# A change to a kernel

A Trainium2 kernel in raw Bass. Each change is traced through the code before it is run; then its result is given, and at the end why.

## The inputs

From the reference program:

~~~python
kernel_name = 'mk_gps_d1_gnn_r8_0aa927'
~~~

The reference program's inputs, by name, type and shape:

~~~text
x: float32 [6250, 256]
src: int32 [200000]
dst: int32 [200000]
L0_gnn_W: float32 [256, 256]
L0_gnn_attn_fc: float32 [4, 128]
L0_gnn_ln_gamma: float32 [256]
L0_gnn_ln_beta: float32 [256]
L0_gnn_ffn_w: float32 [256, 256]
L0_gnn_ffn_b: float32 [256]
L0_mix_Wqkv: float32 [768, 256]
L0_mix_bqkv: float32 [768]
L0_mix_Wproj: float32 [256, 256]
L0_mix_bproj: float32 [256]
L0_mix_temperature: float32 [1, 8, 1, 1]
L0_ffn_gamma: float32 [256]
L0_ffn_beta: float32 [256]
L0_ffn_Wr: float32 [256, 8]
L0_ffn_br: float32 [8]
L0_ffn_W1: float32 [8, 256, 512]
L0_ffn_b1: float32 [8, 512]
L0_ffn_W2: float32 [8, 512, 256]
L0_ffn_b2: float32 [8, 256]
~~~

## The kernel

This version passes the check below. Parts that the changes do not touch are left out, as marked.

~~~python
import math
from contextlib import ExitStack
import numpy as np
import concourse.bass as bass
from concourse import mybir
F32 = mybir.dt.float32
I32 = mybir.dt.int32
BF16 = mybir.dt.bfloat16
ALU = mybir.AluOpType
ACT = mybir.ActivationFunctionType
AX = mybir.AxisListType
P = 128
N = 6250
C = 256
E = 200000
NT = -(-N // P)
NP = NT * P
LAST = N - (NT - 1) * P
GH, GD = 4, 64
TW = C + GH
MH, MD = 8, 32
V1 = MD + 1
XD = MD + MD // 2
PAIRS = MH // 2
KVW = 2 * XD + 2 * V1
MAIN = MD // 2 * MD
TAIL = MD // 2 + MD + 1
FCH = MAIN // P
HEAD2 = 64
# ... lines 30 to 33 left out
SEQ = 11
GROUP_BITS = 9
SORTED = 1
KEYS = 1 << SEQ
LEVELS = SEQ + 7
ROWBITS = 13
KEYTOP = 0x08000000
# ... lines 41 to 46 stand in the diff
STEPS = -(-(NGR + NT - 1) // 4) * 4
LAPS = STEPS // 4
AGT = STEPS - NGR + 1
PLAN = 512
# ... lines 51 to 54 left out
BOFF = [sum(BTILES[:i]) for i in range(len(BATCHES))]
# ... lines 56 to 62 left out
SCALE = float(MD) ** 0.25
# ... lines 64 to 88 left out
class Order:
    def __init__(self, engine, sem, idle=None):
        self.engine, self.sem, self.idle, self.count = engine, sem, idle, 0
    def mark(self, instruction):
        instruction.then_inc(self.sem, 1)
        self.count = self.count + 1
    def settle(self, alone=True):
        self.engine.wait_ge(self.sem, self.count)
        if self.idle is not None and alone:
            self.engine.sem_inc(self.idle, 1)
    def then(self, instruction, alone=True):
        self.mark(instruction)
        self.settle(alone)
# ... lines 102 to 107 left out
def _build(nc, t, ctx):
    def sb(name, shape, dt=F32):
        return ctx.enter_context(nc.sbuf_tensor(name, shape, dt))
    def sem(name):
        return ctx.enter_context(nc.semaphore(name))
    def over(ap, pattern, offset=0):
        return bass.AP(ap.tensor, ap.offset + offset, [list(ap.ap[0])] + [list(x) for x in pattern])
    table = nc.dram_tensor("table", [NP, TW], F32).ap()
# ... lines 116 to 122 left out
    sorted_dram = nc.dram_tensor("sorted_dram", [P * KEYS // GE, GE], I32).ap()
    ident = sb("ident", [P, P])
    agg = sb("agg", [P, AGT, TW])
    sd_tab = sb("sd_tab", [P, NT, 2 * GH])
    row_tab = sb("row_tab", [P, NT, 2 * GH])
    planes = sb("planes", [P, AGT * 4 * GH])
    row_pl = planes[:, :].bitcast(BF16).rearrange("p (a b n) -> p a b n", a=AGT, b=4)
# ... lines 130 to 141 left out
    ones = sb("ones", [P, P])
# ... lines 143 to 155 left out
    def carve(*shape, at=None):
        size = int(np.prod(shape))
        start = used[0] if at is None else at
        if at is None:
            used[0] += size
        assert start + size <= ROOM, (start, size)
# ... lines 162 to 169 left out
    key = [carve(KEYS), carve(KEYS)]
# ... lines 171 to 183 left out
    sq = carve(2, 2 * C + MD)
# ... lines 185 to 187 left out
    whs = carve(2, TW)
# ... lines 189 to 194 left out
    assert used[0] <= PLAN_AT, used[0]
# ... lines 196 to 200 left out
    pc = carve(32)
# ... lines 202 to 207 left out
    G = carve(4, U, TW)
    Gw = carve(2, U, TW)
# ... lines 210 to 212 left out
    feat_tail = carve(2, 2, HEAD2)
    unit_in = carve(4, KVW)
    kvT = carve(MAIN + 2 * HEAD2)
    kv_tail = carve(PAIRS, HEAD2 + V1)
    ysT = carve(4 * P)
# ... lines 218 to 223 left out
    coef = carve(2)
# ... lines 225 to 237 left out
    both = carve(GT, XE)
# ... lines 239 to 264 left out
    assert used[0] - C - early_at >= 2 * GT * C
# ... lines 266 to 268 left out
    assert stage3_end <= stage4_end
# ... lines 270 to 287 left out
    pbank = [ctx.enter_context(nc.psum_tensor(f"bank{i}", [P, 512], F32)) for i in range(8)]
    weight_ps = pbank[0][:, 0:2 * U * GH].rearrange("p (a u h) -> p a u h", a=2, u=U)
    unit_ps = pbank[0][:, 64:64 + 2 * XD]
    s_const = sem("s_const")
# ... lines 292 to 297 stand in the diff
    stats_done = sem("stats_done")
    xn_done = sem("xn_done")
    rs_done = sem("rs_done")
# ... lines 301 to 307 left out
    qkn_done = sem("qkn_done")
    st_out = [sem(f"st_out{i}") for i in range(2)]
    vord_s = sem("vector_order")
    aord_s = sem("scalar_order")
    pord_s = sem("pool_order")
    s_sorted = sem("s_sorted")
# ... lines 314 to 369 left out
    s_zero = sem("s_zero")
# ... lines 371 to 408 left out
    comb_done = sem("comb_done")
    out_done = [sem(f"out_done{i}") for i in range(4)]
    kv_parts = sem("kv_parts")
# ... lines 412 to 418 stand in the diff
    due_parts = {name: [[] for _ in range(TILES)] for name in SKEW}
    for name, skew in SKEW.items():
        for b, begins in BEGIN.items():
            todo = [(BOFF[b] + at + skew[part], part < 6, g, part) for g, at in zip(range(*BATCHES[b + 1]), begins) for part in skew]
# ... lines 423 to 441 left out
    def alone(engine, s, value):
        engine.wait_ge(s, value)
        engine.sem_inc(idle, 1)
# ... lines 445 to 453 stand in the diff
            sp.dma_start(table[rows, :], whs[:, a.slot, :]).then_inc(st_out[a.slot], 16)
            sp.wait_ge(qkn_done, a.n + 1)
            sp.dma_start(q_dram[rows, :], qs[:, a.slot, :]).then_inc(st_out[a.slot], 16)
            sp.dma_start(kv_dram[rows, :, :], kvs[:, a.slot, :, :]).then_inc(st_out[a.slot], 16)
# ... lines 458 to 465 left out
        sp.wait_ge(s_sorted, 1)
        sp.dma_start(sorted_dram.rearrange("(p g) e -> p (g e)", p=P), key[SORTED][:, :].bitcast(I32)).then_inc(s_sorted_out, 16)
# ... lines 468 to 476 left out
        for i in range(2):
            sp.wait_ge(st_out[i], 48 * ((NT + 1 - i) // 2))
# ... lines 479 to 496 left out
        early = [(dst[:, :, :], t[name].rearrange("(c p) n -> p c n", p=P), s_w4) for dst, name in ((ffw, "ffn_w"), (wr, "Wr"))]
        early += [(dst[:, :], t[name].partition_broadcast(P), s_w4)
                  for dst, name in ((ff_b, "ffn_b"), (b_proj, "bproj"))]
        early += [(dst[:, :], t[name].rearrange("(c p) -> p c", p=P), s_w4) for dst, name in ((gn_g, "ln_gamma"), (gn_b, "ln_beta"), (gm, "gamma"), (bt, "beta"))]
        early += [(br[0:XE, :], t["br"].rearrange("(n a) -> n a", a=1), s_w4)]
        early += [(w2[:, e, :, :], t["W2"][e].rearrange("(c p) n -> p c n", p=P), s_w4e) for e in range(XE)]
        for pair in range(PAIRS):
# ... lines 504 to 514 left out
            for dst, src, loaded in early[pair::PAIRS]:
                sp.dma_start(dst, src, allow_slow_non_contiguous=True).then_inc(loaded, 16)
# ... lines 517 to 538 left out
        def load_residual(g):
# ... lines 540 to 543 left out
            dst = own(g, g_b)
            sp.dma_start(dst[:, 0:GT - 1, :], t["x"][g * TOK:g * TOK + full, :].rearrange("(a p) n -> p a n", p=P)).then_inc(x4_loaded[g % 2], 16)
            rest = P if g < NG - 1 else LAST
            sp.dma_start(dst[0:rest, GT - 1, :], t["x"][g * TOK + full:g * TOK + full + rest, :]).then_inc(x4_loaded[g % 2], 16)
# ... lines 548 to 616 left out
    def _(pool):
        o = Order(pool, pord_s, idle)
        o.mark(pool.memset(ident[:], 0.0))
        o.settle()
        o.mark(pool.affine_select(out=ident[:], in_=ident[:], compare_op=ALU.not_equal, fill=1.0, base=0,
                                  pattern=[[-1, P]], channel_multiplier=1))
        o.mark(pool.memset(ones[:], 1.0))
        o.mark(pool.memset(last_row[:], 1.0))
        o.settle()
# ... lines 626 to 631 left out
        o.settle()
# ... lines 633 to 645 left out
        o.settle()
        pool.sem_inc(s_const, 2)
        n = 0
        for dst, src in (
# ... lines 650 to 656 left out
        ):
            pool.dma_start(dst, src).then_inc(s_w, 16)
# ... lines 659 to 663 left out
        for h in range(GH):
            for part, col in ((1, h), (0, GH + h)):
                pool.dma_start(a_blk[GD * (h % 2):GD * (h % 2) + GD, h // 2, col:col + 1],
# ... lines 667 to 669 left out
        o.then(pool.tensor_scalar(fac[:, 0:MH], fac[:, 0:MH], SCALE * SCALE, None, ALU.mult))
        o.then(pool.memset(fac[:, MH:2 * MH], SCALE))
        def norms(a, lo=0):
            s = a.slot
            if lo == 0:
                alone(pool, sums_done, a.n + 1)
            else:
                pool.wait_ge(stats_done, a.n + 3)
                o.then(pool.tensor_tensor(rsum[:, s, lo:NORMS], spread[:, s, :], sq[:, s, 2 * C + 1:2 * C + 2], ALU.add))
            o.then(pool.tensor_scalar(rsum[:, s, lo:NORMS], rsum[:, s, lo:NORMS], 1e-24, None, ALU.max), alone=False)
            o.then(pool.tensor_tensor(rpow[:, s, lo:NORMS], rsum[:, s, lo:NORMS], half[:, lo:NORMS], ALU.pow), alone=False)
            if lo == 0:
# ... lines 682 to 689 left out
            norms(At(i, 0, 2))
            norms(At(i, 1, 2))
        o.count = base + 2 * PER * (NT // 2 - 1)
        for n in range(NT - 3, NT):
# ... lines 694 to 707 stand in the diff
            pool.tensor_copy(ixbuf[:, k.slot, :].bitcast(I32), col_step[:, bass.ds(k.n, 1), :].rearrange("p a u -> p (a u)")).then_inc(idx_ready, 1)
        def gather(k):
            if k.after(4):
                free = pool.value_load(first_step[0:1, bass.ds(k.n - 3, 1)], min_val=1, max_val=STEPS)
# ... lines 712 to 715 left out
            alone(pool, idx_ready, k.n + 1)
# ... lines 717 to 722 left out
        def report(k):
            pool.wait_ge(gathered[k.slot], 16 * U * (k.lap + 1))
            pool.sem_inc(landed, 1)
# ... lines 726 to 755 left out
        def prepare(g, part):
            if part == 0:
                powers(g, 0)
            if part == 2:
                pool.wait_ge(mix_loaded[g % 2], 16 * (g // 2 + 1))
                mix = own(g, g_c)
                pool.tensor_tensor(mix[:, :, :], mix[:, :, :], b_proj[:, :].unsqueeze(1).to_broadcast([P, GT, C]), ALU.add).then_inc(mix_biased, 1)
            if part == 3:
                powers(g, 1)
            if part == 8:
                b = tiles_of[g * GT]
                pool.wait_ge(routed, g + 1)
                for i in range(GT * g, GT * (g + 1)):
                    for k in range(2):
                        pool.indirect_dma_start(xs_dram[b], bass.IndirectOffsetOnAxis(ap=slots[:, k, i:i + 1].bitcast(I32), axis=0),
                                                agg[:, i, 0:C], None).then_inc(scattered, 16)
# ... lines 772 to 795 left out
                else:
                    prepare(g, part)
            for i in due_rows[n]:
                gather_rows(i)
# ... lines 800 to 805 stand in the diff
            if a.after(2):
                act.wait_ge(xn_done, a.n - 1)
            if a.fixed() and a.n == NT - 1:
                act.dma_start(xb[0:LAST, a.slot % 2, :], t["x"][(NT - 1) * P:N, :]).then_inc(x_loaded[a.slot % 2], 16)
            else:
                act.dma_start(xb[:, a.slot % 2, :], t["x"][bass.ds(a.n * P, P), :]).then_inc(x_loaded[a.slot % 2], 16)
        def stats(a):
# ... lines 813 to 816 left out
            o.then(act.activation(junk[:, 0, :], xb[:, s, :], ACT.Copy, scale=-1.0 / (ROOT * C), accum_out=nmean[:, s, :]))
            act.activation(junk[:, 1, :], xb[:, s, :], ACT.Square, scale=1.0 / ROOT, bias=nmean[:, s, :], accum_out=spread[:, s, :]).then_inc(stats_done, 1)
        def apply(a):
# ... lines 820 to 823 left out
            act.activation(xn[:, s, :], xb[:, s, :], ACT.Identity, scale=rpow[:, s, 2 * MH:NORMS], bias=nbias[:, s, :]).then_inc(xn_done, 1)
        def copy_xt(a):
# ... lines 826 to 829 left out
            act.activation(xnT[:, s, :, :].rearrange("p c n -> p (c n)"), pbank[0][:, 0:2 * P], ACT.Copy).then_inc(xt_copied, 1)
        def squares(a):
# ... lines 832 to 835 left out
            act.activation(sq[:, s, 0:C], qk_bank(a)[:, 0:C], ACT.Square, scale=SCALE)
            act.activation(sq[:, s, C:2 * C], qk_bank(a)[:, C:2 * C], ACT.Square).then_inc(sq_done, 1)
        def scaled(a, part):
            s = a.slot % 2
            if part == 0:
                act.wait_ge(rs_done, a.n + 3)
                if a.after(2):
                    act.wait_ge(st_out[s], 48 * a.pair)
            for h in range(MH):
                out = qs[:, s, h * XD:h * XD + MD] if part == 0 else kvs[:, s, h // 2, (h % 2) * XD:(h % 2) * XD + MD]
                j = part * MH + h
                ins = act.activation(out, qk_bank(a)[:, j * MD:(j + 1) * MD], ACT.Copy, scale=rfac[:, s, j:j + 1])
            o.mark(ins)
            if part == 1:
                o.settle()
                x = XD - MD
                q2 = qs[:, s, :].rearrange("p (h d) -> p h d", d=XD)
                act.activation(q2[:, :, MD:XD], q2[:, :, 0:x], ACT.Copy)
                act.activation(over(kvs[:, s, 0, :], [[KVW, PAIRS], [XD, 2], [1, x]], MD),
                               over(kvs[:, s, 0, :], [[KVW, PAIRS], [XD, 2], [1, x]]), ACT.Copy).then_inc(qkn_done, 1)
        def copy_proj(a):
            s = a.slot % 2
            act.wait_ge(proj_made, a.n + 1)
            if a.after(2):
                act.wait_ge(st_out[s], 48 * a.pair)
            act.activation(kvs[:, s, :, 2 * XD:KVW], pbank[4 + s][:, 0:MH * V1].rearrange("p (a e) -> p a e", a=PAIRS), ACT.Copy)
            act.activation(whs[:, s, :], pbank[6 + s][:, 0:TW], ACT.Copy)
            act.activation(sd_tab[:, bass.ds(a.n, 1), :].rearrange("p a n -> p (a n)"), pbank[6 + s][:, C:WIDTH1], ACT.Copy).then_inc(proj_copied, 1)
        def tile1(a):
# ... lines 865 to 873 left out
            if a.after(1):
                scaled(a + -1, 1)
            copy_proj(a)
# ... lines 877 to 883 stand in the diff
        stats(At(0, 1, 6))
        apply(At(0, 0, 6))
        load_x(At(0, 2, 6))
# ... lines 887 to 902 left out
        def copy_oht(k):
# ... lines 904 to 906 left out
            i = act.value_load(istep[0:1, bass.ds(k.n, 1)], min_val=0, max_val=AGT - 1)
            o.mark(act.activation(rowt[:, s, :], row_pl[:, bass.ds(i, 1), :, :].rearrange("p a b n -> p (a b n)"), ACT.Copy))
            act.wait_ge(row_in[s], 16 * (k.lap + 1))
            o.mark(act.activation(away[:, s % 2, :], rows_b[:, s, :], ACT.Abs, bias=minus_p[:, 0:1]))
            o.settle()
            act.sem_inc(rows_taken, 1)
            act.activation(OHT[:, s, :, :].rearrange("p u n -> p (u n)"), away[:, s % 2, :], ACT.Relu, scale=-1.0, bias=ones[:, 0:1]).then_inc(oht_done, 1)
        def exps(k):
# ... lines 915 to 919 left out
            act.activation(Gw[:, k.slot % 2, :, C:TW], e, ACT.Exp).then_inc(den_done, 1)
        def copy_unit(unit, s, loads):
# ... lines 922 to 924 left out
            act.activation(unit_ps[:, :], unit_in[:, s, 0:2 * XD], ACT.Copy).then_inc(unit_copied, 1)
# ... lines 926 to 946 left out
        def lap(i, mode="", q=None, unit=None):
            for s in range(4):
                k = At(i, s, 4)
                if unit is not None:
# ... lines 951 to 959 left out
        def copy_yt():
            act.activation(yT[:, :, :].rearrange("p c n -> p (c n)"), pbank[6][:, 0:2 * P], ACT.Copy).then_inc(yt_copied, 1)
        def copy_yst(q):
            act.wait_ge(y_made, 4 * q + 4)
            for p0 in (0, 64):
                o.mark(act.activation(ysT[p0:p0 + V1, :], pbank[7][p0:p0 + V1, :], ACT.Copy))
            o.settle()
            act.sem_inc(yst_copied, 1)
        def copy_mix(q):
# ... lines 969 to 971 left out
            act.activation(mixo[:, :], pbank[6][:, 0:C], ACT.Copy).then_inc(mix_copied, 1)
        def q_part(q, s):
            first = isinstance(q, int) and q == 0
            for j in range(3):
# ... lines 976 to 979 left out
                lo, w = 4 * j, min(4, 2 * FCH + 1 - 4 * j)
                act.activation(featT[:, s % 2, lo:lo + w, :].rearrange("p c n -> p (c n)"),
                               pbank[3 + j][:, 0:w * P], ACT.Copy).then_inc(ft_copied, 1)
# ... lines 983 to 992 left out
        for pair in range(PAIRS):
# ... lines 994 to 1004 left out
            o.mark(act.activation(kvT[:, 0:512], pbank[5][:, :], ACT.Copy))
            for p0 in (MAIN, MAIN + HEAD2):
                o.mark(act.activation(kvT[:, p0:p0 + HEAD2], pbank[6][:, 0:HEAD2], ACT.Copy))
            o.settle()
            act.sem_inc(kvt_copied, 1)
# ... lines 1010 to 1027 left out
        act.sem_inc(s_act3_end, 1)
# ... lines 1029 to 1031 left out
        def copy_transposed(g, ph):
            for j in range(4):
                act.wait_ge(tr_made, turn(g, ph) * 4 + j + 1)
                for c in range(2):
                    w = min(2, GT - 2 * j)
                    o.mark(act.activation(xT[:, c, 2 * j * P:(2 * j + w) * P], pbank[j % 2][:, c * 2 * P:(c * 2 + w) * P], ACT.Copy))
                o.settle()
                act.sem_inc(tr_copied, 1)
        def copy_logits(g):
# ... lines 1041 to 1044 left out
            o.settle()
            act.sem_inc(log_copied, 1)
# ... lines 1047 to 1055 left out
        def copy_tile(n):
# ... lines 1057 to 1059 left out
            act.activation(xT_t[:, n % 2, :, :].rearrange("p c n -> p (c n)"), pbank[3][:, 0:2 * P], ACT.Copy).then_inc(xt_copied4, 1)
# ... lines 1061 to 1073 left out
        def take_w1(n):
# ... lines 1075 to 1079 left out
            act.activation(w1_t[:, n % 2, :], w1[:, bass.ds(e, 1), :].rearrange("p a n -> p (a n)"), ACT.Copy).then_inc(w1_taken, 1)
# ... lines 1081 to 1085 left out
        for e in range(XE):
            for kc in range(2):
                part = w1[:, e, kc * HID:(kc + 1) * HID]
                o.mark(act.activation(part, part, ACT.Copy, scale=gm[:, kc:kc + 1]))
        o.settle()
# ... lines 1091 to 1101 left out
                load_tile(n + 3)
            hidden(n)
            if n + 2 < TILES:
                take_w1(n + 2)
# ... lines 1106 to 1115 stand in the diff
        neg3 = neg_big[:, :].rearrange("p (u n) -> p u n", u=U)
# ... lines 1117 to 1123 stand in the diff
        dve.wait_ge(s_const, 2)
        o.mark(dve.memset(pc[:, 0:1], 1.0))
        o.settle()
        for j in range(7):
            o.then(dve.tensor_scalar(flipi[:, 0:1], flip[:, 0:1].bitcast(I32), j, 1, ALU.logical_shift_right, ALU.bitwise_and))
            o.then(dve.tensor_copy(pc[:, 10:11], flipi[:, 0:1]))
            o.then(dve.tensor_scalar(pc[:, 1 + j:2 + j], pc[:, 10:11], -2.0, 1.0, ALU.mult, ALU.add))
# ... lines 1131 to 1137 stand in the diff
        o.then(dve.tensor_tensor(k0, k0, k1, ALU.bitwise_or))
        turns = [0]
        def sum_squares():
            turns[0] += 1
            while due_sums and due_sums[0][0] <= turns[0]:
                a = due_sums.pop(0)[1]
                s = a % 2
                dve.wait_ge(sq_done, a + 1)
                if a + 2 < NT:
                    dve.wait_ge(stats_done, a + 3)
# ... lines 1148 to 1168 stand in the diff
        def swap32():
            nonlocal cur
            o.mark(dve.transpose(key[1 - cur][:, :], key[cur][:, :]))
            sum_squares()
# ... lines 1173 to 1205 stand in the diff
        o.then(dve.tensor_reduce(lows[:, 0, :], key[SORTED][:, :].rearrange("p (g e) -> p g e", g=per_row), AX.X, ALU.min))
        o.then(dve.tensor_scalar(lows[:, 1, :].bitcast(I32), lows[:, 0, :].bitcast(I32), ROWBITS + 7, 63, ALU.logical_shift_right, ALU.bitwise_and))
        o.then(dve.tensor_copy(lows[:, 0, :], lows[:, 1, :].bitcast(I32)))
        o.then(dve.tensor_tensor(lows[:, 0, :], lows[:, 0, :], lows[:, 2, :], ALU.add))
        spots = planf[:, 0, 0, :].rearrange("p (q g) -> p q g", g=per_row)
        o.then(dve.tensor_tensor(spots, ident[:, :].unsqueeze(2).to_broadcast([P, P, per_row]),
                                 lows[:, 0, :].unsqueeze(1).to_broadcast([P, P, per_row]), ALU.mult))
        dve.sem_inc(s_firsts_b, 1)
# ... lines 1214 to 1216 left out
        dve.sem_inc(s_dmax, 1)
# ... lines 1218 to 1221 left out
        for b in range(4):
            o.then(dve.tensor_scalar(junk2[:, :], start_b[:, :], dsp[:, b:b + 1], None, ALU.is_le, ALU.add, accum_out=pc[:, b:b + 1]))
        o.then(dve.tensor_scalar(pc[:, 0:4], pc[:, 0:4], -1.0, None, ALU.add))
        o.then(dve.tensor_copy(pidx[:, :], pc[:, 0:4]))
        o.mark(dve.tensor_scalar(picks[:, :, 64], pc[:, 0:4], 1.0, None, ALU.add))
        o.then(dve.tensor_scalar(lows[:, 1, :].bitcast(I32), pidx[:, :], 3, None, ALU.bitwise_and))
        o.mark(dve.tensor_copy(picks[:, :, 32], lows[:, 1, :].bitcast(I32)))
        o.then(dve.tensor_tensor(pc[:, 4:8], dsp[:, 0:4], pc[:, 0:4], ALU.subtract))
        o.then(dve.tensor_scalar(pc[:, 8:12], pc[:, 4:8], float(P), None, ALU.mult))
        o.then(dve.tensor_scalar(picks[:, :, 0], pc[:, 4:8], float(AGT - 1), None, ALU.min))
        dve.sem_inc(s_pidx, 1)
        cols = planf[:, 0, :, :].rearrange("p b e -> p (b e)")
        ki0 = key[0][:, :].bitcast(I32)
        o.then(dve.tensor_scalar(ki0, key[SORTED][:, :].bitcast(I32), (1 << ROWBITS) - 1, None, ALU.bitwise_and))
        o.then(dve.tensor_copy(cols, ki0))
        dve.sem_inc(s_pint, 1)
        def steps_from(part):
            for b in range(4):
                n = 4 * part + b
                dve.wait_ge(s_pT, n + 1 + part)
                src = pbank[n % 4][:, :].rearrange("p (u k) -> p k u", u=U)
                dst = (row_step if part else col_step)[:, :, :].rearrange("p (k b) u -> p b k u", b=4)[:, b, :, :]
                dve.tensor_copy(dst, src).then_inc(s_pTc, 1)
# ... lines 1245 to 1248 left out
        o.then(dve.tensor_tensor(sh, sd_tab[:, :, GH:2 * GH], dmax[:].unsqueeze(1).to_broadcast([P, NT, GH]), ALU.add))
# ... lines 1250 to 1253 left out
        o.then(dve.tensor_copy(rest, rs2))
        for j in range(3):
            o.then(dve.tensor_copy(pb, rest))
            o.mark(dve.tensor_copy(row_pl[:, 0:NT, j + 1, 0:GH], pb[:, :, 0:GH]))
# ... lines 1258 to 1264 stand in the diff
        pk = plan[:, :, :].rearrange("p b e -> p (b e)").bitcast(I32)
        o.then(dve.tensor_scalar(pk, pk, ROWBITS, (1 << ROWBITS) - 1, ALU.logical_shift_right, ALU.bitwise_and))
        for b in range(4):
            o.mark(dve.tensor_scalar(planf[:, 1, b, :], plan[:, b, :].bitcast(I32), pc[:, 8 + b:9 + b], None, ALU.subtract))
        o.settle()
        dve.sem_inc(s_pint, 1)
        dve.tensor_copy(rows_b[:, :, :], planf[:, 1, :, :]).then_inc(s_rows, 1)
        dve.wait_ge(s_pTc, 5)
# ... lines 1273 to 1295 stand in the diff
        dve.sem_inc(s_plan, 1)
        dve.sem_inc(s_rowtab, 1)
        def one_hot(k):
            s = k.slot
            if k.after(4):
                dve.wait_ge(agg_made, k.n - 3)
            dve.tensor_tensor(OH[:, s, :, :], iota_f[:].unsqueeze(1).to_broadcast([P, U, P]),
                              row_step[:, bass.ds(k.n, 1), :].rearrange("p a u -> p (a u)").unsqueeze(2).to_broadcast([P, U, P]),
                              ALU.is_equal).then_inc(oh_done, 1)
        def ahead(k):
            word = dve.value_load(words[:, bass.ds(k.n, 1)], min_val=0, max_val=(AGT - 1) * PLAN + PLAN - 1)
            need = word & (PLAN - 1)
            tile = nc.s_assert_within(word >> int(math.log2(PLAN)), 0, AGT - 1, skip_runtime_bounds_check_because="the word itself is checked")
            return need, (need + 3) & 3, tile
        def scores(k, slot, need):
# ... lines 1311 to 1319 left out
            o.then(dve.tensor_tensor(z, ps[:, :, 0:GH], G[:, bass.ds(slot, 1), :, C:TW].rearrange("p a u n -> p (a u) n"), ALU.add))
# ... lines 1321 to 1323 left out
        def weigh(k, slot):
            h = k.slot % 2
            dve.wait_ge(w_done, k.n + 1)
            over_h = weight_ps[:, h, :, :].unsqueeze(3).to_broadcast([P, U, GH, GD])
            dve.tensor_tensor(Gw[:, h, :, 0:C].rearrange("p u (h d) -> p u h d", h=GH),
                              G[:, bass.ds(slot, 1), :, 0:C].rearrange("p a u (h d) -> p (a u) h d", h=GH), over_h, ALU.mult).then_inc(gw_done, 1)
        def add(k, i):
            dve.wait_ge(agg_made, k.n + 1)
            if k.after(1):
                alone(dve, agg_added, k.n)
            row = agg[:, bass.ds(i, 1), :].rearrange("p a n -> p (a n)")
            dve.tensor_tensor(row, row, pbank[1 + k.slot % 2][:, 0:TW], ALU.add).then_inc(agg_added, 1)
        def features(unit, s, used):
            dve.wait_ge(unit_copied, unit + 1)
            used()
            f, ft = feat[:, s % 2, :, :], feat_tail[:, s % 2, :, :]
            x, y = unit_in[:, s, :], unit_ps[:, :]
            h = MD // 2
            dve.tensor_tensor(f.rearrange("p h (d i) -> p h d i", i=MD), over(y, [[XD, 2], [0, h], [1, MD]]),
                              over(x, [[XD, 2], [1, h], [1, MD]]), ALU.mult).then_inc(feat_done, 1)
            dve.tensor_tensor(ft[:, :, 0:h], over(y, [[XD, 2], [1, h]]), over(x, [[XD, 2], [1, h]], h), ALU.mult).then_inc(feat_done, 1)
            dve.tensor_copy(ft[:, :, h:h + MD], over(y, [[XD, 2], [1, MD]])).then_inc(feat_done, 1)
# ... lines 1346 to 1360 left out
        def normalise_y(q):
            dve.wait_ge(untr_made, q + 1)
            y3 = over(pbank[6][:, :], [[64, MH], [1, V1]])
# ... lines 1364 to 1366 left out
            o.then(dve.tensor_tensor(ysb[:, :].rearrange("p (h d) -> p h d", h=MH), y3[:, :, 1:V1],
                                     yrec[:, :].unsqueeze(2).to_broadcast([P, MH, MD]), ALU.mult))
            dve.sem_inc(y_done, 1)
        def lap(i, extra=None):
            slot = dve.snap(slot_reg, min_val=0, max_val=3)
            for s in range(4):
# ... lines 1373 to 1375 left out
                if extra is not None:
# ... lines 1377 to 1396 left out
        for pair in range(PAIRS):
# ... lines 1398 to 1406 left out
            for half_ in range(2):
                dve.wait_ge(kvc_made, 2 * pair + half_ + 1)
                if half_ == 0:
                    for c in range(FCH):
                        src = over(pbank[7][:, :], [[HEAD2, 2], [1, V1]], c * P)
                        o.mark(dve.tensor_scalar(kvm[:, 2 * pair:2 * pair + 2, c, :], src, coef[:, 0:1] if c == 0 else 1.0 / N, None, ALU.mult))
                else:
                    for p0 in (0, HEAD2):
                        o.mark(dve.tensor_scalar(kv_tail[p0:p0 + TAIL, pair, p0:p0 + V1], pbank[7][p0:p0 + TAIL, p0:p0 + V1], coef[p0:p0 + TAIL, 1:2], None, ALU.mult))
                o.settle()
                dve.sem_inc(kvc_copied, 1)
# ... lines 1418 to 1432 left out
        add(At(LAPS - 1, 3, 4), AGT - 1)
        dve.wait_ge(agg_added, STEPS)
        o.then(dve.tensor_reduce(dmax[:], zmax[:].rearrange("p u h -> p h u"), AX.X, ALU.max))
        dve.sem_inc(s_edges_end, 1)
# ... lines 1437 to 1439 left out
        def variance(g, src, scale, shift):
            m = mv[:, g % 2, :, :]
            for j in range(GT):
                o.mark(dve.bn_stats(st[:, j, :], src[:, j, :]))
            o.settle()
            for j in range(GT):
                o.mark(dve.bn_aggr(m[:, j, :], st[:, j, :]))
            o.settle()
            o.then(dve.tensor_scalar(m[:, :, 1], m[:, :, 1], scale, shift, ALU.mult, ALU.add))
            dve.sem_inc(var_ready, 1)
        def norm(g, ph, src, dst):
            dve.wait_ge(rstd_ready, turn(g, ph) + 1)
            for j in range(GT):
                o.mark(dve.tensor_scalar(dst[:, j, :], src[:, j, :], mv[:, g % 2, j, 0:1], rs[:, g % 2, j:j + 1], ALU.subtract, ALU.mult))
            o.settle()
        L, eq, r1, m1, r2, m2, tmp, w = (rt[:, j, :, :] for j in range(8))
        def top(values, chosen, best):
            o.then(dve.tensor_reduce(best[:, :, 0], values, AX.X, ALU.max))
            o.then(dve.tensor_tensor(eq, values, best[:, :, 0:1].to_broadcast([P, GT, XE]), ALU.is_equal))
            o.then(dve.tensor_tensor(eq, eq, dsp[:, 32:40].unsqueeze(1).to_broadcast([P, GT, XE]), ALU.mult))
            o.then(dve.tensor_reduce(best[:, :, 1], eq, AX.X, ALU.max))
            o.then(dve.tensor_tensor(chosen, eq, best[:, :, 1:2].to_broadcast([P, GT, XE]), ALU.is_equal))
        def prepare(g, part):
            tiles = slice(g * GT, (g + 1) * GT)
            xg = agg[:, tiles, 0:C]
            gb, gc = own(g, g_b), own(g, g_c)
            if part == 0:
                for hh in range(GH):
                    o.mark(dve.tensor_tensor(xg[:, :, hh * GD:(hh + 1) * GD], xg[:, :, hh * GD:(hh + 1) * GD],
                                             den[:, tiles, hh:hh + 1].to_broadcast([P, GT, GD]), ALU.mult))
                o.settle()
# ... lines 1471 to 1473 left out
            if part == 1:
                norm(g, 0, xg, gc)
                dve.sem_inc(tr_ready, 1)
            if part == 3:
# ... lines 1478 to 1485 left out
                dve.sem_inc(x1_ready, 1)
                variance(g, gb, 1.0 + LN_EPS, LN_EPS * LN_EPS)
            if part == 4:
                xn2 = agg[:, tiles, 0:C]
                norm(g, 1, gb, xn2)
                dve.sem_inc(tr_ready, 1)
            if part == 6:
# ... lines 1493 to 1501 left out
                o.settle()
                if g == NG - 1:
                    o.mark(dve.tensor_scalar(ma[:, GT - 1, :], ma[:, GT - 1, :], edge[:, 3:4], None, ALU.mult))
                    o.mark(dve.tensor_scalar(mb[:, GT - 1, :], mb[:, GT - 1, :], edge[:, 3:4], None, ALU.mult))
                    o.settle()
                o.then(dve.tensor_tensor(both[:, :, :], ma, mb, ALU.add))
                dve.sem_inc(mask_ready, 1)
                o.then(dve.tensor_tensor(w[:, :, 0], r2[:, :, 0], r1[:, :, 0], ALU.subtract))
                dve.sem_inc(rexp_ask, 1)
# ... lines 1511 to 1515 left out
            if part == 8:
# ... lines 1517 to 1521 left out
                while d < GT:
                    o.mark(dve.tensor_tensor(vb[:, d:GT, :], va[:, d:GT, :], va[:, 0:GT - d, :], ALU.add))
                    o.mark(dve.tensor_copy(vb[:, 0:d, :], va[:, 0:d, :]))
                    o.settle()
# ... lines 1526 to 1529 left out
                o.then(dve.tensor_tensor(slot[:, :, :], slot[:, :, :], seg_end[:, :].unsqueeze(1).to_broadcast([P, GT, XE]), ALU.add))
# ... lines 1531 to 1540 left out
                o.settle()
                dve.sem_inc(routed, 1)
# ... lines 1543 to 1545 left out
        def make_list(b):
# ... lines 1547 to 1557 left out
            while d < XE:
                o.mark(dve.tensor_tensor(eb_[:, d:XE], ea[:, d:XE], ea[:, 0:XE - d], ALU.add))
                o.mark(dve.tensor_copy(eb_[:, 0:d], ea[:, 0:d]))
                o.settle()
# ... lines 1562 to 1564 left out
            here = slice(BOFF[b], BOFF[b] + n)
            shape = [1, n, XE - 1]
            behind, moved = past[0:1, 0, 0:n * (XE - 1)].rearrange("p (a e) -> p a e", e=XE - 1), past[0:1, 1, 0:n * (XE - 1)].rearrange("p (a e) -> p a e", e=XE - 1)
            o.then(dve.tensor_tensor(behind, jrow[0:1, 0:n].unsqueeze(2).to_broadcast(shape), ea[0:1, 0:XE - 1].unsqueeze(1).to_broadcast(shape), ALU.is_ge))
            o.mark(dve.tensor_reduce(jacc[0:1, 0, 0:n], behind, AX.X, ALU.add))
            o.then(dve.tensor_tensor(moved, behind, step[0:1, 0:XE - 1].unsqueeze(1).to_broadcast(shape), ALU.mult))
            o.mark(dve.tensor_copy(tile_e[0:1, here].bitcast(I32), jacc[0:1, 0, 0:n]))
# ... lines 1572 to 1574 left out
            o.then(dve.tensor_copy(tile_r[0:1, here].bitcast(I32), jacc[0:1, 0, 0:n]))
            dve.sem_inc(listed, 1)
# ... lines 1577 to 1581 left out
            for k in range(2):
                chosen = mask[:, k, 0:nt * XE].rearrange("p (a e) -> p a e", e=XE)
                o.then(dve.tensor_tensor(picked[:, 0:nt, :], chosen, few[:, 7, :].unsqueeze(1).to_broadcast([P, nt, XE]), ALU.mult))
# ... lines 1585 to 1587 left out
            dve.sem_inc(placed, 1)
# ... lines 1589 to 1603 left out
        o.mark(dve.tensor_copy(gn_bb[:, :, :], gn_b[:, :].unsqueeze(2).to_broadcast([P, 2, P])))
        o.settle()
        dve.sem_inc(s_fold, 1)
# ... lines 1607 to 1614 left out
        o.settle()
        dve.sem_inc(s_fold, 1)
# ... lines 1617 to 1620 left out
        o.then(dve.tensor_tensor(den[:, :, :], mxs[:].unsqueeze(1).to_broadcast([P, NT, GH]), row_tab[:, :, GH:2 * GH], ALU.subtract))
        dve.sem_inc(eps_ask, 1)
# ... lines 1623 to 1648 left out
    def _(pe):
        pe.wait_ge(s_const, 2)
# ... lines 1651 to 1664 left out
        def project(a):
            s = a.slot % 2
            pe.wait_ge(xt_copied, a.n + 1)
            if a.after(3):
                pe.wait_ge(qkn_done, a.n - 2)
# ... lines 1670 to 1696 left out
        pe.matmul(pbank[0][:, 0:NGR], ones[:, :], planf[:, 0, 0, 0:NGR], start=True, stop=True).then_inc(s_firsts_b, 1)
        pe.wait_ge(qkn_done, NT)
# ... lines 1699 to 1746 left out
        def kv_turn(pair):
# ... lines 1748 to 1754 left out
            pe.transpose(pbank[7][:, 0:P], kvT[:, MAIN:MAIN + 2 * HEAD2], ident[:]).then_inc(kvc_made, 1)
        def ft_part(q, s):
            first = isinstance(q, int) and q == 0
            pe.wait_ge(feat_done, 3 * (NT * PAIRS + 4 * q + s + 1))
            for j in range(3):
# ... lines 1760 to 1762 left out
                for x in range(4 if j < 2 else 1):
                    src = feat[:, s % 2, j, x * P:(x + 1) * P] if j < 2 else feat_tail[:, s % 2, :, :].rearrange("p h n -> p (h n)")
# ... lines 1765 to 1833 left out
        pe.sem_inc(s_pe3_end, 1)
# ... lines 1835 to 1837 left out
        def transposes(g, ph):
            pe.wait_ge(tr_ready, turn(g, ph) + 1)
            for j in range(4):
# ... lines 1841 to 1843 left out
                for jj in range(min(2, GT - 2 * j)):
                    for c in range(2):
                        src = agg[:, g * GT + 2 * j + jj, c * P:(c + 1) * P] if ph else own(g, g_c)[:, 2 * j + jj, c * P:(c + 1) * P]
                        ins = pe.transpose(pbank[j % 2][:, (2 * c + jj) * P:(2 * c + jj + 1) * P], src, ident[:])
                ins.then_inc(tr_made, 1)
        def prepare(g, part):
# ... lines 1850 to 1880 left out
            if part == 8:
                pe.wait_ge(mask_ready, g + 1)
                src = both[:, :, :].rearrange("p a e -> p (a e)")
                pe.matmul(pbank[2][:, 64:64 + GT * XE], tri[:, :], src, start=True, stop=True, skip_group_check=True)
                pe.matmul(pbank[2][:, 128:128 + GT * XE], ones[:, :], src, start=True, stop=True, skip_group_check=True).then_inc(rank_made, 1)
# ... lines 1886 to 1966 left out
~~~

## The check

Each version is built for the chip and then run in the instruction-level simulator with its race detector on. The run must end, and the outputs must be finite and agree with the reference within bounds. A version can fail by a data race, a semaphore race, a deadlock, NaN or inf, wrong values, a read of memory that it has not written, or a refusal by the build. The simulator fills memory that was never written with NaN and refuses most reads of bytes that still belong to an earlier tile. The race detector takes semaphore waits and drains, with what follows from them, as order. Queue order serves between TensorE's matmuls and transposes, except in the row-tile case below; on another engine it does not order a compute instruction's write after an earlier compute instruction's read, whatever the distance. It also counts as data races, when nothing orders them, two engines on one PSUM bank and 32-partition quadrant, reads included; two matmuls from different row tiles of one tiling mode into one bank and quadrant; and two Pool instructions in which different Q7 cores both read or both write the same 16 partitions, the cores being counted from each operand's start partition. A wait on an engine's compute instruction covers its earlier compute instructions. Most reads of SBUF or PSUM bytes last written under another tensor's name are refused, padding included.

## Change 1, to the kernel above

~~~diff
--- before.py
+++ after.py
@@ -41,6 +41,7 @@
 PADKEY = KEYTOP | ((1 << ROWBITS) - 1) << ROWBITS
 EP = 125
 EF = E // EP
+FULL = 96
 U = 4
 GE = U * P
 NGR = -(-E // GE)
@@ -292,6 +293,7 @@
     s_w = sem("s_w")
     s_edges_in = sem("s_edges_in")
     s_vconst = sem("s_vconst")
+    s_agg = sem("s_agg")
     s_prep = sem("s_prep")
     s_prep_done = sem("s_prep_done")
     x_loaded = [sem(f"x_loaded{i}") for i in range(2)]
@@ -412,7 +414,7 @@
     KL = -(-NT // 4)
     LAPS_K = PAIRS * KL
     assert NT % 4 == 1 and LAPS_K + NT < LAPS - 1
-    due_sums = [(12 + a * 160 // NT, a) for a in range(NT)]
+    due_sums = [(16 + a * 150 // NT, a) for a in range(NT)]
     SKEW = {"dve": {0: 0, 1: 1, 3: 4, 4: 6, 6: 9, 7: 10, 8: 11}, "act": {2: 3, 5: 8, 7: 10}, "pe": {2: 3, 3: 4, 5: 8, 6: 9, 8: 10},
             "pool": {0: 0, 2: 4, 3: 5, 8: 11}, "sp": {1: 1, 2: 4, 3: 7, 5: 8}}
     BEGIN = {0: (0, 9, 18), 1: (0, 10)}
@@ -445,9 +447,11 @@
     block = ctx.enter_context(nc.Block())
     @block.sync
     def _(sp):
+        edges = [t[name].rearrange("(p f) -> p f", p=EP) for name in ("src", "dst")]
+        sp.dma_start(key[0][0:FULL, 0:EF].bitcast(I32), edges[0][0:FULL, :]).then_inc(s_edges_in, 16)
+        sp.dma_start(key[1][0:EP, 0:EF].bitcast(I32), edges[1][:, :]).then_inc(s_edges_in, 16)
         sp.wait_ge(s_vconst, 1)
-        sp.dma_start(key[0][0:EP, 0:EF].bitcast(I32), t["src"].rearrange("(p f) -> p f", p=EP)).then_inc(s_edges_in, 16)
-        sp.dma_start(key[1][0:EP, 0:EF].bitcast(I32), t["dst"].rearrange("(p f) -> p f", p=EP)).then_inc(s_edges_in, 16)
+        sp.dma_start(key[0][FULL:EP, 0:EF].bitcast(I32), edges[0][FULL:EP, :]).then_inc(s_edges_in, 16)
         def store_tile(a):
             rows = bass.ds(a.n * P, P)
             sp.wait_ge(proj_copied, a.n + 1)
@@ -694,14 +698,30 @@
             norms(At(n // 2, n % 2, 2))
         pool.wait_ge(s_dmax, 1)
         pool.partition_all_reduce(dmax[:], mxs[:], P, bass.bass_isa.ReduceOp.max).then_inc(s_dmax_all, 1)
+        pool.wait_ge(qkn_done, NT)
+        for i in range(2):
+            pool.wait_ge(st_out[i], 48 * ((NT + 1 - i) // 2))
+        pool.wait_ge(s_sorted, 1)
+        h = MD // 2
+        o.mark(pool.memset(feat_tail[:, :, :, 0:TAIL - 1], 0.0))
+        o.mark(pool.memset(feat_tail[:, :, :, TAIL - 1:TAIL], 1.0))
+        o.mark(pool.memset(feat_tail[:, :, :, TAIL:HEAD2], 0.0))
+        o.mark(pool.memset(kv_tail[:, :, :], 0.0))
+        o.mark(pool.memset(ysT[:, :], 0.0))
+        o.then(pool.memset(coef[:, 0:1], 1.0 / N), alone=False)
+        o.then(pool.memset(coef[0:MD, 0:1], 0.5 / N), alone=False)
+        for p0 in (0, HEAD2):
+            o.then(pool.memset(coef[p0 + MD:p0 + HEAD2, 1:2], SCALE ** 4 / N), alone=False)
+            o.then(pool.memset(coef[p0 + MD:p0 + MD + h, 1:2], SCALE ** 2 / N), alone=False)
+            o.then(pool.memset(coef[p0:p0 + MD, 1:2], SCALE ** 2 / N), alone=False)
+            o.then(pool.memset(coef[p0:p0 + h, 1:2], 1.0 / N), alone=False)
+        pool.sem_inc(s_zero, 1)
         pool.wait_ge(s_sorted_out, 16)
         pool.wait_ge(s_pidx, 1)
         for b in range(4):
             pool.indirect_dma_start(plan[:, b, :].bitcast(I32), None, sorted_dram,
                                     bass.IndirectOffsetOnAxis(ap=pidx[:, b:b + 1], axis=0)).then_inc(s_pgather, 16)
         pool.wait_ge(s_pTc, 4)
-        for i in range(2):
-            pool.wait_ge(st_out[i], 48 * ((NT + 1 - i) // 2))
         def take_index(k):
             if k.after(4):
                 alone(pool, gathered[k.slot], 16 * U * k.lap)
@@ -800,6 +820,8 @@
     @block.scalar
     def _(act):
         o = Order(act, aord_s)
+        act.wait_ge(s_const, 2)
+        act.activation(agg[:, :, :].rearrange("p a n -> p (a n)"), ones[:, 0:1].to_broadcast([P, AGT * TW]), ACT.Copy, scale=0.0).then_inc(s_agg, 1)
         act.wait_ge(s_prep, 1)
         act.activation(w_h[:, :, C:WIDTH1], pbank[7][:, 0:4 * GH].rearrange("p (c n) -> p c n", c=2), ACT.Copy).then_inc(s_prep_done, 1)
         def load_x(a):
@@ -877,7 +899,6 @@
             if a.inside(NT - 3):
                 stats(a + 3)
         PER = 3
-        act.wait_ge(s_const, 2)
         load_x(At(0, 0, 6))
         load_x(At(0, 1, 6))
         stats(At(0, 0, 6))
@@ -1106,10 +1127,10 @@
     @block.vector
     def _(dve):
         o = Order(dve, vord_s)
-        o.mark(dve.memset(key[0][:, :].bitcast(I32), PADKEY))
-        o.mark(dve.memset(key[1][:, :].bitcast(I32), 0))
+        o.mark(dve.memset(key[0][FULL:P, 0:EF].bitcast(I32), PADKEY))
         o.settle()
         dve.sem_inc(s_vconst, 1)
+        o.mark(dve.memset(key[0][:, EF:KEYS].bitcast(I32), PADKEY))
         o.mark(dve.memset(row_pl[:, :, :, :], 0.0))
         o.mark(dve.memset(ones_b[:], 1.0))
         o.mark(dve.memset(zero_b[:], 0.0))
@@ -1117,7 +1138,6 @@
         o.mark(dve.memset(neg3[:, :, 0:GH], -BIG))
         o.mark(dve.memset(neg3[:, :, GH:4 * 2 * GH], 0.0))
         o.mark(dve.memset(zmax[:], -3e38))
-        o.mark(dve.memset(agg[:], 0.0))
         o.mark(dve.memset(picks[:, :, :], 0.0))
         o.settle()
         o.mark(dve.memset(row_pl[:, :, 0, 0:GH], BIG))
@@ -1131,7 +1151,10 @@
         o.mark(dve.memset(pc[:, 8:9], 1.0))
         o.settle()
         o.then(dve.tensor_tensor(pc[:, 16:24], pc[:, 1:9], pc[:, 0:8], ALU.mult))
-        dve.wait_ge(s_edges_in, 32)
+        for negated, col in ((24, 7), (25, 22), (26, 0)):
+            o.mark(dve.tensor_scalar(pc[:, negated:negated + 1], pc[:, col:col + 1], -1.0, None, ALU.mult))
+        o.settle()
+        dve.wait_ge(s_edges_in, 48)
         k0 = key[0][0:EP, 0:EF].bitcast(I32)
         k1 = key[1][0:EP, 0:EF].bitcast(I32)
         o.then(dve.tensor_scalar(k0, k0, ROWBITS, KEYTOP, ALU.logical_shift_left, ALU.bitwise_or))
@@ -1148,21 +1171,25 @@
                 dve.wait_ge(rs_done, a + 1)
                 dve.tensor_reduce(rsum[:, s, :], sq[:, s, :].rearrange("p (h d) -> p h d", d=MD), AX.X, ALU.add).then_inc(sums_done, 1)
         cur = 0
-        def compare(bit, updown):
+        def compare(bit):
             nonlocal cur
             a, b = key[cur][:, :], key[1 - cur][:, :]
             d = 1 << bit
-            if updown is None:
-                pat = [[2 * d, KEYS // (2 * d)], [1, d]]
-                runs = [(0, pat, False)]
-            else:
-                blk = 1 << updown
-                pat = [[2 * blk, KEYS // (2 * blk)], [2 * d, blk // (2 * d)], [1, d]]
-                runs = [(0, pat, False), (blk, pat, True)]
-            for off, pat, down in runs:
-                lo, hi = over(a, pat, off), over(a, pat, off + d)
-                o.mark(dve.tensor_tensor(over(b, pat, off), lo, hi, ALU.max if down else ALU.min))
-                o.mark(dve.tensor_tensor(over(b, pat, off + d), lo, hi, ALU.min if down else ALU.max))
+            pat = [[2 * d, KEYS // (2 * d)], [1, d]]
+            lo, hi = over(a, pat), over(a, pat, d)
+            o.mark(dve.tensor_tensor(over(b, pat), lo, hi, ALU.min))
+            o.mark(dve.tensor_tensor(over(b, pat, d), lo, hi, ALU.max))
+            sum_squares()
+            o.settle()
+            cur = 1 - cur
+        def mirror(m):
+            nonlocal cur
+            a, b = key[cur][:, :], key[1 - cur][:, :]
+            blk, d = 1 << m, 1 << (m - 1)
+            up, back = [[blk, KEYS // blk], [1, d]], [[blk, KEYS // blk], [-1, d]]
+            lo, hi = over(a, up), over(a, back, blk - 1)
+            o.mark(dve.tensor_tensor(over(b, up), lo, hi, ALU.min))
+            o.mark(dve.tensor_tensor(over(b, back, blk - 1), lo, hi, ALU.max))
             sum_squares()
             o.settle()
             cur = 1 - cur
@@ -1173,33 +1200,35 @@
             o.settle()
             cur = 1 - cur
         for m in range(1, SEQ):
-            for bit in range(m - 1, -1, -1):
-                compare(bit, m)
+            mirror(m)
+            for bit in range(m - 2, -1, -1):
+                compare(bit)
         for m in range(SEQ, LEVELS + 1):
-            if m == 17 or m == 18:
-                dst = 0
+            across = range(m - SEQ - 1, 4, -1)
+            if across:
+                sign = {17: [(7, 24)], 18: [(0, 26), (22, 25)]}[m]
+                for bit, (here, there) in zip(across, sign):
+                    w = 32 << (bit - 5)
+                    a, b = key[cur][:, :], key[1 - cur][:, :]
+                    for p0 in range(0, P, w):
+                        p1 = p0 ^ w
+                        o.mark(dve.tensor_scalar(b[p0:p0 + w, :], a[p1:p1 + w, :], pc[p1:p1 + w, there:there + 1], None, ALU.mult))
+                    o.settle()
+                    o.then(dve.scalar_tensor_tensor(a, a, pc[:, here:here + 1], b, ALU.mult, ALU.min))
+                o.then(dve.tensor_scalar(key[0][:, :], key[cur][:, :], pc[:, 6:7], None, ALU.mult))
+                cur = 0
             else:
-                dst = 1 - cur
-            o.then(dve.tensor_scalar(key[dst][:, :], key[cur][:, :], pc[:, 16 + m - SEQ:17 + m - SEQ], None, ALU.mult))
-            cur = dst
-            for bit in range(m - SEQ - 1, 4, -1):
-                assert cur == 0
-                w = 32 << (bit - 5)
-                for p0 in range(0, P, w):
-                    p1 = p0 ^ w
-                    o.mark(dve.tensor_copy(key[1][p0:p0 + w, :], key[0][p1:p1 + w, :]))
-                o.settle()
-                for p0 in range(0, P, w):
-                    op = ALU.max if p0 & w else ALU.min
-                    o.mark(dve.tensor_tensor(key[0][p0:p0 + w, :], key[0][p0:p0 + w, :], key[1][p0:p0 + w, :], op))
-                o.settle()
+                o.then(dve.tensor_scalar(key[1 - cur][:, :], key[cur][:, :], pc[:, 16 + m - SEQ:17 + m - SEQ], None, ALU.mult))
+                cur = 1 - cur
             if m > SEQ:
                 swap32()
                 for bit in range(min(m - SEQ - 1, 4), -1, -1):
-                    compare(bit, None)
+                    compare(bit)
                 swap32()
-            for bit in range(SEQ - 1, (GROUP_BITS if m == LEVELS else 0) - 1, -1):
-                compare(bit, None)
+            if m == SEQ:
+                mirror(m)
+            for bit in range(SEQ - 2 if m == SEQ else SEQ - 1, (GROUP_BITS if m == LEVELS else 0) - 1, -1):
+                compare(bit)
         assert cur == SORTED and not due_sums
         dve.sem_inc(s_sorted, 1)
         per_row = KEYS // GE
@@ -1258,7 +1287,8 @@
             o.mark(dve.tensor_copy(row_pl[:, 0:NT, j, GH:2 * GH], pb[:, :, GH:2 * GH]))
             o.then(dve.tensor_copy(part, pb))
             o.then(dve.tensor_tensor(rest, rest, part, ALU.subtract))
-        steps_from(0)
+            if j == 0:
+                steps_from(0)
         dve.wait_ge(s_pT, 5)
         dve.tensor_copy(tables[0:65, :].rearrange("p (k b) -> p b k", b=4), pbank[4][0:65, :].rearrange("p (b k) -> p b k", b=4)).then_inc(s_pTc, 1)
         dve.wait_ge(s_pgather, 64)
@@ -1273,23 +1303,11 @@
         o.then(dve.tensor_copy(words[:, 0:PLAN - 1], gneed[:, 1:PLAN]))
         o.then(dve.scalar_tensor_tensor(words[:, 1:PLAN - 1], istep[:, 0:PLAN - 2], float(PLAN), words[:, 1:PLAN - 1], ALU.mult, ALU.add))
         dve.wait_ge(qkn_done, NT)
+        dve.wait_ge(s_agg, 1)
         for i in range(2):
             dve.wait_ge(st_out[i], 48 * ((NT + 1 - i) // 2))
-        o.mark(dve.memset(coef[:, 0:1], 1.0 / N))
-        h = MD // 2
-        for p0 in (0, HEAD2):
-            o.mark(dve.memset(coef[p0 + MD:p0 + HEAD2, 1:2], SCALE ** 4 / N))
-            o.mark(dve.memset(coef[p0:p0 + MD, 1:2], SCALE ** 2 / N))
-        o.mark(dve.memset(feat_tail[:, :, :, :], 0.0))
-        o.mark(dve.memset(kv_tail[:, :, :], 0.0))
         o.mark(dve.memset(zeros[:, :], 0.0))
-        o.mark(dve.memset(ysT[:, :], 0.0))
-        o.settle()
-        o.mark(dve.memset(coef[0:MD, 0:1], 0.5 / N))
-        for p0 in (0, HEAD2):
-            o.mark(dve.memset(coef[p0 + MD:p0 + MD + h, 1:2], SCALE ** 2 / N))
-            o.mark(dve.memset(coef[p0:p0 + h, 1:2], 1.0 / N))
-        o.mark(dve.memset(feat_tail[:, :, :, TAIL - 1:TAIL], 1.0))
+        dve.wait_ge(s_zero, 1)
         steps_from(1)
         dve.wait_ge(s_pTc, 9)
         o.settle()
~~~

### Trace

1. Hunks in order.
- FULL=96 is added, and so is semaphore s_agg.
- due_sums becomes 16 + a*150//NT.
- SP loads src rows 0:96 and all of dst before `sp.wait_ge(s_vconst, 1)`, and src rows 96:125 after it.
- Pool gains waits and memsets of feat_tail, kv_tail, ysT and coef, plus `pool.sem_inc(s_zero, 1)`. Its st_out waits move up.
- ScalarE zeroes agg and increments s_agg. Its s_const wait moves up.
- VectorE: smaller key memsets, no agg memset, pc columns 24 to 26, and an s_edges_in wait of 48.
- New `mirror`, plain `compare`, and a fused cross-partition stage.
- `steps_from(0)` moves into the j loop.
- VectorE's coef/tail memsets go, replaced by waits on s_agg and s_zero.

2. Are all bytes of key[0] written once, in order? EF=1600, KEYS=2048. Rows 0:96 cols 0:1600 come by DMA. Rows 96:128 come by memset (start 96, 32 rows), and rows 96:125 are then overwritten by the DMA behind s_vconst, whose increment follows `o.settle()`. Cols 1600:2048 are memset under a mark, and the settle after picks covers it. Rows 125:128 keep PADKEY. The three DMAs total 48, the waited value, so no partial sum can satisfy the wait.

3. key[1] is no longer zeroed. It is read at k1 = [0:125, 0:1600], exactly what the DMA writes. The next access to key[1] is the output of mirror(1): even columns by `up` and odd by `back` at offset 1, 1024 each, so the whole row is written before any read.

4. Mirror indices. For m=1, blk=2, d=1 it pairs 0 with 1. For m=5, blk=32, d=16 it pairs j with 31-j over 64 blocks. For m=11, blk=2048, d=1024 there is one block, with the last pair 1023 and 1024. The offset blk-1 minus d-1 stays at least d, so the two outputs are disjoint and in range. Operands start on partition 0 and the step is -1.

5. Does mirror still sort when odd rows were multiplied by -1 at m=11? Both halves are then descending. A followed by reversed B is descending then ascending, which is bitonic, so min/max still splits it and each half stays bitonic. The compares on bits 9..0 finish it. For m<11 the halves ascend. Sound.

6. Signs at m=17. After m=16 the rows hold pc6·x. b[p] = -pc7·a[p1], with pc6[p1] = -pc6[p] (bit 5 flipped, taking flip as the partition index; its fill is left out). Hence b = pc7·pc6·x'. `scalar_tensor_tensor` gives min(pc7·pc6·x, pc7·pc6·x'), that is pc6 times min or max in the pc7 domain. The multiply by pc[:, 6:7] restores it. The scalar is sliced at p1, like its tensor.

7. Signs at m=18. For bit 6, w=64, there=26 is -1: b = -a[p1] = pc7[p]·x', and the min gives pc7 times min/max. For bit 5, here=22 = pc7·pc6 and there=25 = -pc22: a·pc22 = pc6·x and b = pc6·x'. Times pc6, the domain is 1, ascending. The old path ended with pc23 = pc8·pc7 = pc7, the same domain. Columns 24 to 26 lie inside carve(32), and their sources are settled by `o.then` before the new marks.

8. Order inside that stage. The copies read key[cur] and write key[1-cur], `o.settle()` follows, and the in-place combine is an `o.then`. The next bit's write of b comes after that settle. Both SBUF tensor inputs of the combine start at partition 0, so the two-quadrant hang does not apply.

9. Does cur end at SORTED=1? The 55 flips for m=1..10 give 1. m=11: multiply 0, 11 turns 1. m=12: 0, then 14 turns leave 0. m=13: 1, 15 turns 0. m=14: 1, 16 turns 1. m=15: 0, 17 turns 1. m=16: 0, 18 turns 0. m=17: set to 0, 18 turns 0. m=18: 0, then 2+5+2=9 turns give 1. The assert holds.

10. due_sums. The last is 16 + 7200//49 = 162. Turns are 66 + 98 + 9 = 173, so the list empties and `not due_sums` holds.

11. agg on ScalarE: AGT=50, so 13000 elements, below the 64K limit. `ones` is memset by Pool and settled before `pool.sem_inc(s_const, 2)`, which ScalarE waits on. 1.0·0.0 gives 0. VectorE's first `add` comes after `dve.wait_ge(s_agg, 1)`. That activation precedes the s_prep wait, so nothing circular arises.

12. coef values: rows 32:64 get SCALE^4, 32:48 SCALE^2, 0:32 SCALE^2, 0:16 1/N, repeated at +64, matching the removed block. The starts are 0, 32, 64 and 96. A write starting at 32 runs on cores counted from zero while the full-height one used cores 2 and 3, a cross-core overlap. Each is an `o.then`, so a completion wait stands between them. feat_tail is split 0:48, 48:49 and 49:64, disjoint, with the same cores.

13. Can Pool deadlock? It waits for qkn_done 49, which needs its own norms (already issued), sums from the sort (162 of 173), and ScalarE. st_out totals are 48·25 and 48·24, SP's full counts. None needs s_zero. VectorE waits for s_pgather 64 before s_zero, and Pool increments s_zero before it gathers without waiting for anything later from VectorE. The dropped st_out wait still precedes the table gathers.

14. Do the earlier Pool memsets overwrite live data? key[1] is still being read for sorted_dram and key[0] still takes ki0. G (4160) and Gw (2080) are carved before feat_tail, against the keys' 4096 columns. If both stages start near the arena's front, feat_tail lies past the keys. The reset of used[0] and the carves at 171 to 183 are left out, as are the places of lows and junk2. The stage-1 buffers (sq, qs, kvs, whs) are closed by the qkn_done and st_out waits, and the sort itself by s_dmax.

15. Is s_zero used elsewhere? It was declared already, and no printed line increments or waits on it. A 16-step DMA use in a left-out line would mix with this 1. The printed lines show none.

16. `steps_from(0)` after j=0: its s_pT waits follow from s_pint, already incremented. It marks nothing on the Order, and the plain copies signal s_pTc. Earlier release of Pool's s_pTc wait of 4 changes no count.

17. Readers of the Pool-filled buffers come after `dve.wait_ge(s_zero, 1)` and then s_plan, and the last memset is settled before the increment. `zeros` is still marked and settled by VectorE.

18. Weighing: the sort algebra, parity and counts all close. The riskiest new access is Pool's memset of the carved tails while VectorE still plans. It is closed for stage-1 data by `pool.wait_ge(qkn_done, NT)` and the st_out waits, and for the keys only by layout. The forecast is that the version passes, with a race or semaphore race from left-out lines as the residual risk.

Verdict before the run: it passes the check (chance of passing: 75 in 100).

### Result

The version passed the check. It also gave the right result on a Trainium2 chip.

## Why change 1 passed

A near version failed with a data race:

~~~text
RaceCondition: Serialization hazard (Pool instruction with Q7 core 2 writing SBUF partitions 32-47 then Pool instruction with Q7 core 0 writing SBUF partitions 32-47): the earlier instruction is Pool instruction #248 and engine Pool is only synchronized with Pool instructions through #245 when the current instruction issues; two Q7 cores both reading, or both writing, the same 16 SBUF partitions at the same time can corrupt data and hang the Pool engine (seen on trn2 hardware). Make the Pool engine wait for the earlier instruction's completion before it issues the current one.
Earlier instruction:
[cut]
~~~

From that version to this one:

~~~diff
--- before.py
+++ after.py
@@ -704,18 +704,16 @@
         pool.wait_ge(s_sorted, 1)
         h = MD // 2
-        o.mark(pool.memset(coef[:, 0:1], 1.0 / N))
-        for p0 in (0, HEAD2):
-            o.mark(pool.memset(coef[p0 + MD:p0 + HEAD2, 1:2], SCALE ** 4 / N))
-            o.mark(pool.memset(coef[p0:p0 + MD, 1:2], SCALE ** 2 / N))
-        o.mark(pool.memset(feat_tail[:, :, :, :], 0.0))
+        o.mark(pool.memset(feat_tail[:, :, :, 0:TAIL - 1], 0.0))
+        o.mark(pool.memset(feat_tail[:, :, :, TAIL - 1:TAIL], 1.0))
+        o.mark(pool.memset(feat_tail[:, :, :, TAIL:HEAD2], 0.0))
         o.mark(pool.memset(kv_tail[:, :, :], 0.0))
         o.mark(pool.memset(ysT[:, :], 0.0))
-        o.settle(alone=False)
-        o.mark(pool.memset(coef[0:MD, 0:1], 0.5 / N))
+        o.then(pool.memset(coef[:, 0:1], 1.0 / N), alone=False)
+        o.then(pool.memset(coef[0:MD, 0:1], 0.5 / N), alone=False)
         for p0 in (0, HEAD2):
-            o.mark(pool.memset(coef[p0 + MD:p0 + MD + h, 1:2], SCALE ** 2 / N))
-            o.mark(pool.memset(coef[p0:p0 + h, 1:2], 1.0 / N))
-        o.mark(pool.memset(feat_tail[:, :, :, TAIL - 1:TAIL], 1.0))
-        o.settle(alone=False)
+            o.then(pool.memset(coef[p0 + MD:p0 + HEAD2, 1:2], SCALE ** 4 / N), alone=False)
+            o.then(pool.memset(coef[p0 + MD:p0 + MD + h, 1:2], SCALE ** 2 / N), alone=False)
+            o.then(pool.memset(coef[p0:p0 + MD, 1:2], SCALE ** 2 / N), alone=False)
+            o.then(pool.memset(coef[p0:p0 + h, 1:2], 1.0 / N), alone=False)
         pool.sem_inc(s_zero, 1)
         pool.wait_ge(s_sorted_out, 16)
~~~

The easiest place to break is Pool's run of `coef` memsets, because their start partitions differ. By the check's rule, Q7 cores are counted from each operand's start partition. `coef[:, 0:1]` starts at 0, so core 2 writes partitions 32-47. `coef[p0 + MD:p0 + HEAD2, 1:2]` with p0 = 0 starts at 32, so core 0 writes those same partitions.

The columns differ, which does not help: two cores writing the same 16 partitions at once is the hazard, and Pool program order does not hold one core for another. In the near version both memsets were only `o.mark`, with `o.settle(alone=False)` coming later. Its message reports exactly core 2, then core 0, on 32-47, with Pool synchronised only through #245 and the earlier instruction being #248. That #248 is `coef[:, 0:1]` is likely, since the message's operand is cut.

Here `o.then(pool.memset(coef[:, 0:1], 1.0 / N), alone=False)` waits for completion before the start-32 write, and every later `coef` memset is an `o.then` too. The only memsets left on `o.mark`, those of `feat_tail`, `kv_tail` and `ysT`, all start at partition 0 and so use the same cores. `feat_tail` is split into columns 0:48, 48:49 and 49:64, so no byte is written twice.

The trace in hindsight. The forecast was right. Step 12 decided it: it names core counting from the start partition, the overlap with cores 2 and 3, and the completion wait in each `o.then`. The recounts agree: 66 + 98 + 9 = 173 turns, last due sum 162, `cur` ending at 1, and 13000 `agg` elements.

Step 18 ranked the carved layout as riskier than the core overlap, while the near run failed on the overlap. Step 14 rested on left-out carves, step 15 on unseen uses of `s_zero`, and step 6 on the unprinted fill of `flip`. The pass settles those doubts for the simulator, and the right result on the chip agrees.

To carry over. When memsets move to Pool, list each operand's start partition. Between neighbours that touch the same 16 partitions from different starts, look for a completion wait, even when their columns are disjoint.
